# A change to a kernel

A Trainium2 kernel in raw Bass. Each change is traced through the code before it is run; then its result is given, and at the end why.

## The inputs

From the reference program:

~~~python
kernel_name = 'mk_hybrid_d1_jaxref_r8_079c1e'
~~~

The reference program's inputs, by name, type and shape:

~~~text
L0_attn_a_x: float32 [16, 512, 128]
L0_attn_a_norm_w: float32 [128]
L0_attn_a_in_proj_w: float32 [512, 128]
L0_attn_a_conv_w: float32 [256, 4]
L0_attn_a_conv_b: float32 [256]
L0_attn_a_x_proj_w: float32 [40, 256]
L0_attn_a_dt_w: float32 [256, 8]
L0_attn_a_dt_b: float32 [256]
L0_attn_a_A_log: float32 [256, 16]
L0_attn_a_Dp: float32 [256]
L0_attn_a_out_proj_w: float32 [128, 256]
L0_attn_a_ff_w1: float32 [128, 128]
L0_attn_a_ff_b1: float32 [128]
L0_attn_a_ff_w2: float32 [128, 128]
L0_attn_a_ff_b2: float32 [128]
L0_attn_a_ff_ln_w: float32 [128]
L0_attn_a_ff_ln_b: float32 [128]
L0_attn_b_W_in: float32 [128, 128]
L0_attn_b_b_in: float32 [128]
L0_attn_b_B_mat: float32 [128, 16]
L0_attn_b_C_mat: float32 [16, 128]
L0_attn_b_W_B: float32 [128, 128]
L0_attn_b_b_B: float32 [128]
L0_attn_b_W_D: float32 [128, 128]
L0_attn_b_b_D: float32 [128]
L0_attn_b_W_out: float32 [128, 128]
L0_attn_b_b_out: float32 [128]
L0_attn_b_W_ig: float32 [128, 16]
L0_attn_b_b_ig: float32 [16]
L0_attn_b_W_fg: float32 [128, 16]
L0_attn_b_b_fg: float32 [16]
L0_attn_b_gamma: float32 [128]
L0_attn_b_beta: float32 [128]
L0_ffn_w_q: float32 [128, 1024]
L0_ffn_keys: float32 [8, 32, 2, 64]
L0_ffn_w_down: float32 [8192, 128]
L0_ffn_w_up: float32 [8192, 128]
~~~

## The kernel

This version passes the check below. Parts that the changes do not touch are left out, as marked.

~~~python
from contextlib import ExitStack
import concourse.bass as bass
from concourse import mybir
ALU = mybir.AluOpType
ACT = mybir.ActivationFunctionType
F32 = mybir.dt.float32
BF16 = mybir.dt.bfloat16
I32 = mybir.dt.int32
U32 = mybir.dt.uint32
AX_X = mybir.AxisListType.X
P = 128
NB, T = 16, 512
NT = T // P
DI = 256
NH = DI // P
NS = 16
NK = 4
DR = 8
HEADS, KEYS, DK = 8, 32, 64
GR = 2 * HEADS
SIM = GR * KEYS
EPS = 1e-5
EXP_AND_LN = "natural_log_exp_and_others"
GELU_AND_TANH = "gelu_and_others"
SILU = "silu_and_others"
SIGMOID = "sigmoid_and_others"
BC = 2 * NS
PART = (0, 64, 96)
DT0 = 32
IG, FG, BX = 0, 32, 64
NDA = 4
NBC = 3
NP = 4
NCR = 1
BUFFER = [n % NP for n in range(NS)]
HALF = NT // 2
SPREAD = [(0, 0)] + [x for n in range(NS) for x in ((0, n + 1), (1, n)) if x[1] < NS]
LEAD = 3
PRE, CORE, POST = "pre", "core", "post"
OFFSET = {PRE: 1, CORE: 0, POST: -1}
DEPTH = 4
LAST_ITERATION = NB - 1 + DEPTH
LOOP_FROM, LOOP_TO = 5, 15
TURN = 4 * NS
SLOTS = {
    "pe_turn_x": (PRE, (6,)),
    "pe_conv": (PRE, (15, 19, 22, 27)),
    "pe_xproj": (PRE, (30,)),
    "pe_dt": (PRE, (37, 44)),
    "pe_skip": (CORE, (25,)),
    "pe_out": (POST, (1,)),
    "pe_ff1": (POST, (2,)),
    "pe_ff2": (POST, (6,)),
    "pe_ln_a": (POST, (15,)),
    "pe_turn_e1": (POST, (25,)),
    "pe_sim_e1": (POST, (28, 36, 40, 44)),
    "pe_sum_e1": (POST, (89, 101)),
    "pe_turn_b": (POST, (111,)),
    "pe_xp": (POST, (115,)),
    "pe_gate": (POST, (116,)),
    "pe_y": (POST, (130,)),
    "pe_z": (POST, (134,)),
    "pe_ln_c": (POST, (145,)),
    "pe_turn_e2": (POST, (183,)),
    "pe_sim_e2": (POST, (186, 188, 193, 195)),
    "pe_sum_e2": (POST, (243, 250)),
    "act_rstd_x": (PRE, (0,)),
    "act_rms_x": (PRE, (1,)),
    "act_keep_x": (PRE, (16,)),
    "act_turn_x": (PRE, (14,)),
    "act_conv": (PRE, (21, 22, 30, 32)),
    "act_silu": (PRE, (33,)),
    "act_dbl": (PRE, (40,)),
    "act_soft": (PRE, (42, 47)),
    "act_split": (PRE, (41, 44)),
    "act_exp": (PRE, (47,)),
    "act_ln": (PRE, (48,)),
    "act_skip": (CORE, (1,)),
    "act_out": (POST, (1,)),
    "act_gelu": (POST, (11,)),
    "act_rstd_a": (POST, (19,)),
    "act_rstd_e1": (POST, (22,)),
    "act_turn_e1": (POST, (32,)),
    "act_gelu_e1": (POST, (77, 84)),
    "act_scale_e1": (POST, (87, 87, 88, 94)),
    "act_out_e1": (POST, (98, 106)),
    "act_rstd_b": (POST, (106,)),
    "act_turn_b": (POST, (112,)),
    "act_xp": (POST, (117,)),
    "act_gate": (POST, (125,)),
    "act_tanh": (POST, (136,)),
    "act_rstd_c": (POST, (145,)),
    "act_rstd_e2": (POST, (172,)),
# ... lines 94 to 101 left out
    "dve_x1": (POST, (20,)),
    "dve_stats_e1": (POST, (20,)),
    "dve_norm_e1": (POST, (26,)),
    "dve_top_e1": (POST, (37, 41, 48, 50)),
    "dve_index_e1": (POST, (41, 50)),
    "dve_dot_e1": (POST, (61, 71, 76, 80)),
    "dve_weigh_e1": (POST, (86, 86)),
    "dve_stats_b": (POST, (106,)),
    "dve_norm_b": (POST, (109,)),
    "dve_scan_b": (POST, (127,)),
    "dve_stats_c": (POST, (141,)),
    "dve_x3": (POST, (156,)),
    "dve_stats_e2": (POST, (172,)),
    "dve_norm_e2": (POST, (183,)),
    "dve_top_e2": (POST, (188, 192, 196, 200)),
    "dve_index_e2": (POST, (194, 203)),
    "dve_dot_e2": (POST, (215, 218, 224, 226)),
    "dve_weigh_e2": (POST, (234, 236)),
    "pool_rest": (PRE, (35,)),
    "pool_delta": (PRE, (48,)),
    "pool_x1": (POST, (0,)),
    "pool_x3": (POST, (113,)),
    "pool_fetch_e1": (POST, (37, 47, 51, 52)),
    "pool_fetch_e2": (POST, (197, 197, 214, 219)),
    "sp_xres": (POST, (17,)),
    "sp_store": (POST, (240,)),
}
LAST_SLOTS = {
    "pe_out": (POST, (0,)),
    "pe_ff1": (POST, (12,)),
    "pe_ff2": (POST, (14,)),
    "pe_ln_a": (POST, (14,)),
    "pe_turn_e1": (POST, (27,)),
    "pe_sim_e1": (POST, (28, 30, 40, 41)),
    "pe_sum_e1": (POST, (91, 99)),
    "pe_turn_b": (POST, (109,)),
    "pe_xp": (POST, (114,)),
# ... lines 139 to 188 left out
POOL_STATES = (1, 9, 11)
DVE_STATES = tuple(n for n in range(NS) if n not in POOL_STATES)
def offset(phase, slot):
    return OFFSET[phase] - slot // TURN
def due(stage, i, q, slot):
    phase, slots = SLOTS[stage]
    last = isinstance(i, int) and i >= NB and stage in LAST_SLOTS
    for k, own in enumerate(slots):
        new = LAST_SLOTS[stage][1][k] if last else own
        both = last and i == NB and new // TURN < own // TURN
        for x in (own, new) if both else (new,):
            o = offset(phase, x)
            assert -DEPTH <= o <= OFFSET[phase] and new // TURN <= own // TURN
            if x % TURN == slot and (not isinstance(i, int) or 0 <= i + o < NB):
                yield i + o, (q + o) % 2, k
def at(b, per, k=0):
    return b * per + (k + 1)
def later(b):
    return not (isinstance(b, int) and b == 0)
def second(b):
    return not (isinstance(b, int) and b < 2)
def phases(i):
    return {p for p, o in OFFSET.items() if p != POST and 0 <= i + o < NB}
def run_pipeline(eng, iteration):
    iteration(-1, 1, phases(-1))
    for i in range(LOOP_FROM):
        iteration(i, i % 2, phases(i))
    every = {PRE, CORE}
    with eng.Fori(LOOP_FROM, LOOP_TO - 1, 2) as i:
        iteration(i, LOOP_FROM % 2, every)
        iteration(i + 1, 1 - LOOP_FROM % 2, every)
    for i in range(LOOP_TO, LAST_ITERATION + 1):
        iteration(i, i % 2, phases(i))
def build(nc, A):
    with ExitStack() as ctx:
        def sb(name, shape, dt=F32):
            return ctx.enter_context(nc.sbuf_tensor(name, shape, dt))
        def sem(name):
            return ctx.enter_context(nc.semaphore(name))
        ident = sb("ident", [P, P])
        pick = sb("pick", [P, BC], BF16)
        w_taps = sb("w_taps", [P, NK, DI])
        w_res = sb("w_res", [P, DI])
        w_xproj = sb("w_xproj", [P, NH, P])
        w_dt = sb("w_dt", [P, DI])
        w_out = sb("w_out", [P, NH, P])
        w_ff1 = sb("w_ff1", [P, P])
        w_ff2, w_ff2_ln = sb("w_ff2", [P, P]), sb("w_ff2_ln", [P, P])
        w_xp = sb("w_xp", [P, P])
        w_gate = sb("w_gate", [P, P])
        w_c = sb("w_c", [P, P])
        w_d = sb("w_d", [P, P])
        w_y, w_y_ln = sb("w_y", [P, P]), sb("w_y_ln", [P, P])
        centre, centre_a, centre_c = (sb(n, [P, P]) for n in ("centre", "centre_a", "centre_c"))
        w_sim = sb("w_sim", [P, SIM])
        ln_b = sb("ln_b", [P, P])
        beta = sb("beta", [P, P])
        rank_rev = sb("rank_rev", [P, SIM], BF16)
        decay = sb("decay", [P, NH, NS])
        norm_w = sb("norm_w", [P, 1])
# ... lines 249 to 261 left out
        eps = sb("eps", [P, 1])
        idle_dve = sb("idle_dve", [P, 1])
        x_in = sb("x_in", [P, NT, P])
        xn0 = [sb(f"xn0_{q}", [P, NT, P]) for q in range(2)]
        xr = sb("xr", [P, NT, P])
        xrT = sb("xrT", [P, NK - 1 + T])
        ucs = [sb(f"ucs{q}", [P, 2 * NH, T]) for q in range(2)]
        dbl = sb("dbl", [P, T])
        split = [sb(f"split{q}", [P, T], BF16) for q in range(2)]
        soft = sb("soft", [P, NH, T])
        delta = [sb(f"delta{q}", [P, NH, T]) for q in range(2)]
        du = [sb(f"du{q}", [P, NH, T]) for q in range(2)]
        st0, mv0 = sb("st0", [P, NT, 6]), sb("mv0", [P, NT, 2])
        ln0, rs0, m20, rr0, s20 = (sb(n, [P, NT]) for n in ("ln0", "rs0", "m20", "rr0", "s20"))
        dA = sb("dA", [P, NDA, NH, T])
        hp = sb("hp", [P, NP, NH, T])
        c_row = sb("c_row", [P, NCR, T])
        outT, h1T, x_res = (sb(n, [P, T]) for n in ("outT", "h1T", "x_res"))
        rest = soft[:, NH - 1, :]
        stA, mvA, lnA, rsA = sb("stA", [P, NT, 6]), sb("mvA", [P, NT, 2]), sb("lnA", [P, NT]), sb("rsA", [P, NT])
        stB, mvB, lnB, rsB = sb("stB", [P, NT, 6]), sb("mvB", [P, NT, 2]), sb("lnB", [P, NT]), sb("rsB", [P, NT])
        stC, mvC, lnC, rsC = sb("stC", [P, NT, 6]), sb("mvC", [P, NT, 2]), sb("lnC", [P, NT]), sb("rsC", [P, NT])
        x1 = [sb(f"x1_{q}", [P, NT, P]) for q in range(2)]
        x2 = sb("x2", [P, NT, P])
        x3 = [sb(f"x3_{q}", [P, NT, P]) for q in range(2)]
        xnb = sb("xnb", [P, NT, P])
        xnbT = sb("xnbT", [P, T])
        xpT, gates = (sb(n, [P, T]) for n in ("xpT", "gates"))
        off0 = sb("off0", [P, NT])
        class Experts:
            def __init__(self, n):
                self.xn = sb(f"xn{n}", [P, NT, P])
                self.xnT = sb(f"xnT{n}", [P, T])
                self.rows = sb(f"rows{n}", [P, NT, HEADS, 2 * P])
                self.st, self.mv = sb(f"st{n}", [P, NT, 6]), sb(f"mv{n}", [P, NT, 2])
                self.ln, self.rs = sb(f"ln{n}", [P, NT]), sb(f"rs{n}", [P, NT])
                self.top = sb(f"top{n}", [P, NT, GR])
# ... lines 299 to 326 left out
        bcast = [ctx.enter_context(nc.psum_tensor(f"bcast{k}", [P, 1, T], F32)) for k in range(NBC)]
        ysum = ctx.enter_context(nc.psum_tensor("ysum", [P, NH, T], F32))
        bank = [ctx.enter_context(nc.psum_tensor(f"bank{k}", [P, T], F32)) for k in range(3)]
        weights_in = sem("weights_in")
        cleared = sem("cleared")
        made = sem("made")
        folded = sem("folded")
        x_loaded = sem("x_loaded")
        p_stats = sem("p_stats")
        p_logged = sem("p_logged")
        p_rstd = sem("p_rstd")
        p_square = sem("p_square")
        p_scale = sem("p_scale")
        p_offset = sem("p_offset")
        p_kept = sem("p_kept")
        p_normed = sem("p_normed")
        p_turned = sem("p_turned")
        p_turned_sb = sem("p_turned_sb")
        conv_mm = sem("conv_mm")
        conv_sb = sem("conv_sb")
        silu_done = sem("silu_done")
        dbl_mm = sem("dbl_mm")
        dbl_sb = sem("dbl_sb")
        rest1 = sem("rest1")
        part2 = sem("part2")
        rest2 = sem("rest2")
        split_done = sem("split_done")
        dt_mm = sem("dt_mm")
        dt_sb = sem("dt_sb")
        dt_exp = sem("dt_exp")
        dt_log = sem("dt_log")
        delta_done = sem("delta_done")
        du_done = sem("du_done")
        decays = sem("decays")
        b_spread = sem("b_spread")
        c_spread = sem("c_spread")
        fed = sem("fed")
        scanned = sem("scanned")
        read_out = sem("read_out")
        c_kept = sem("c_kept")
        pool_read = sem("pool_read")
        y_sum = sem("y_sum")
        skip_scaled = sem("skip_scaled")
        y_gated = sem("y_gated")
# ... lines 371 to 416 left out
        def everywhere(row):
            return row.partition_broadcast(P)
# ... lines 419 to 431 left out
        padded_loads = [
# ... lines 433 to 435 left out
            (b_gate[FG:FG + NS, :], A["b_fg"]),
        ] + [(w_xproj[:, :, r:r + BC], A["xproj_t"][:, :, DR:DR + BC]) for r in PART]
        LOADS = len(loads) + len(padded_loads)
        with nc.Block() as setup:
            @setup.sync
            def _(sp):
                sp.dma_start(x_in[:], A["x"][0]).then_inc(x_loaded, 16)
                for dst, src in loads[0::2]:
                    sp.dma_start(dst, src).then_inc(weights_in, 16)
                sp.wait_ge(cleared, 1)
                for dst, src in padded_loads[0::2]:
                    sp.dma_start(dst, src).then_inc(weights_in, 16)
            @setup.gpsimd
            def _(pool):
                pool.memset(ident[:], 0.0).then_inc(made, 1)
                pool.wait_ge(made, 1)
                pool.affine_select(out=ident[:], in_=ident[:], compare_op=ALU.not_equal, fill=1.0, base=0,
                                   pattern=[[-1, P]], channel_multiplier=1).then_inc(made, 1)
                pool.iota(rank_i, pattern=[[0, GR], [-1, KEYS]], base=KEYS, channel_multiplier=0).then_inc(made, 1)
            @setup.vector
            def _(dve):
                for tile in (w_xproj, w_dt, w_gate, w_c, b_gate, gates, dA, xrT, split[0], split[1], dbl):
                    nc.vector.memset(tile[:], 0.0)
                nc.vector.memset(eps[:], EPS).then_inc(cleared, 1)
                dve.wait_ge(made, 3)
                nc.vector.tensor_copy(rank_rev[:], rank_i)
                dve.wait_ge(cleared, 1)
                nc.vector.tensor_tensor(pick[:], ident[:, 0:BC], ident[:, PART[1]:PART[1] + BC],
                                        ALU.add).then_inc(cleared, 1)
                dve.wait_ge(cleared, 2)
                nc.vector.tensor_tensor(pick[:], pick[:], ident[:, PART[2]:PART[2] + BC], ALU.add)
                dve.wait_ge(weights_in, 16 * LOADS)
                nc.vector.tensor_scalar(in_t, in_t, norm_w[:, 0:1], None, ALU.mult).then_inc(cleared, 1)
                dve.wait_ge(cleared, 3)
                nc.vector.tensor_copy(w_res[:], in_t[:, DI:2 * DI])
                for k in range(NK):
                    nc.vector.tensor_tensor(w_taps[:, k, :], in_t[:, 0:DI], taps[:, k, :], ALU.mult)
                nc.vector.tensor_tensor(b_xpy[:], b_xp[:], b_y[:], ALU.add)
                dve.wait_ge(folded, 1)
                nc.vector.tensor_copy(w_sim[:], bank[0][:])
                nc.vector.tensor_copy(w_gate[:, BX:BX + NS], bank[1][:, 0:NS])
                nc.vector.tensor_copy(b_bx[0:NS, :], bank[1][0:NS, NS:NS + 1]).then_inc(cleared, 1)
                dve.wait_ge(folded, 2)
                nc.vector.tensor_tensor(b_ff1[:], b_ff1[:], bank[2][:, 0:1], ALU.subtract)
                nc.vector.tensor_tensor(b_d[:], b_d[:], bank[2][:, 1:2], ALU.subtract)
                nc.vector.tensor_tensor(b_gate[0:FG + NS, :], b_gate[0:FG + NS, :], bank[2][0:FG + NS, 2:3], ALU.subtract)
                nc.vector.tensor_tensor(b_bx[0:NS, :], b_bx[0:NS, :], bank[2][BX:BX + NS, 2:3],
                                        ALU.subtract).then_inc(cleared, 1)
                nc.vector.tensor_reduce(means[:, 0:1], w_ff2[:], AX_X, ALU.add)
                nc.vector.tensor_reduce(means[:, 1:2], w_y[:], AX_X, ALU.add)
                nc.vector.tensor_scalar(centre[:], ident[:], 1.0 / P, None, ALU.subtract).then_inc(cleared, 1)
                dve.wait_ge(cleared, 6)
                nc.vector.tensor_scalar(means, means, 1.0 / P, None, ALU.mult).then_inc(cleared, 1)
                dve.wait_ge(cleared, 7)
                nc.vector.tensor_scalar(w_ff2[:], w_ff2[:], means[:, 0:1], None, ALU.subtract)
                nc.vector.tensor_scalar(w_y[:], w_y[:], means[:, 1:2], None, ALU.subtract).then_inc(cleared, 1)
                dve.wait_ge(cleared, 8)
                nc.vector.tensor_tensor(centre_a[:], centre[:], ln_w, ALU.mult)
                nc.vector.tensor_tensor(centre_c[:], centre[:], gamma, ALU.mult)
                nc.vector.tensor_tensor(w_ff2_ln[:], w_ff2[:], ln_w, ALU.mult)
                nc.vector.tensor_tensor(w_y_ln[:], w_y[:], gamma, ALU.mult).then_inc(cleared, 1)
            @setup.scalar
            def _(act):
                for dst, src in loads[1::2]:
                    act.dma_start(dst, src).then_inc(weights_in, 16)
                act.wait_ge(cleared, 1)
                for dst, src in padded_loads[1::2]:
                    act.dma_start(dst, src).then_inc(weights_in, 16)
                act.wait_ge(weights_in, 16 * LOADS)
                nc.scalar.activation(decay[:], decay[:], ACT.Exp).then_inc(p_scale, 1)
                act.wait_ge(p_scale, 1)
                nc.scalar.mul(decay[:], decay[:], -1.0).then_inc(p_scale, 1)
            @setup.tensor
            def _(pe):
# ... lines 510 to 514 left out
                nc.tensor.matmul(bank[1][0:NS, NS:NS + 1], b_mat[:], b_wb[:], start=True, stop=True,
                                 skip_group_check=True).then_inc(folded, 1)
                nc.tensor.matmul(bank[2][:, 0:1], w_ff1[:], b_ff2[:], start=True, stop=True, skip_group_check=True)
                nc.tensor.matmul(bank[2][:, 1:2], w_d[:], b_y[:], start=True, stop=True, skip_group_check=True)
                pe.wait_ge(cleared, 4)
                nc.tensor.matmul(bank[2][:, 2:3], w_gate[:], b_y[:], start=True, stop=True,
                                 skip_group_check=True).then_inc(folded, 1)
        P_SCALE0 = 2
        def multiplied(c, n):
            if n in POOL_STATES:
                return pool_read, at(c, len(POOL_STATES), POOL_STATES.index(n))
            return read_out, at(c, len(DVE_STATES), DVE_STATES.index(n))
        def spread_used(c, k):
            w, n = SPREAD[k]
            if w == 0:
                return fed, at(c, NS, n)
            if n in POOL_STATES:
                return c_kept, at(c, len(POOL_STATES), POOL_STATES.index(n))
            return multiplied(c, n)
# ... lines 534 to 557 left out
        def _(pe):
            busy, half_done = {}, set()
            def claim(k, i):
                assert k not in half_done
                if k in busy:
                    s, per, nth, off = busy[k]
                    pe.wait_ge(s, at(i + off, per, nth))
            def fill(k, i, m, stage, step, s, per, nth=0):
                phase, slots = SLOTS[stage]
                busy[k] = (s, per, nth, m - i if isinstance(i, int) else offset(phase, slots[step]))
            def turn(k, src, s):
                for t in range(NT):
                    mm = nc.tensor.transpose(bank[k][:, t * P:(t + 1) * P], src[:, t, :], ident[:])
                mm.then_inc(s, 1)
            def token_major(k, src, weight, rest_of, centring, s):
                for t in range(NT):
                    tok = slice(t * P, (t + 1) * P)
                    nc.tensor.matmul(bank[k][:, tok], src[:, tok], weight[:], start=True, stop=False,
                                     skip_group_check=True)
                    mm = nc.tensor.matmul(bank[k][:, tok], rest_of[:, tok], centring[:], start=False,
                                          stop=True, skip_group_check=True)
                mm.then_inc(s, 1)
            def experts_sim(e, k, i, m, stage, t):
                claim(k, i)
                if t == 0:
                    pe.wait_ge(e.turned_sb, at(m, 1))
                nc.tensor.matmul(bank[k][:], e.xnT[:, t * P:(t + 1) * P], w_sim[:], start=True,
                                 stop=True).then_inc(e.sim, 1)
                fill(k, i, m, stage, t, e.masked, NT, t)
            def experts_sum(e, k, i, m, stage, half, residual):
# ... lines 588 to 604 left out
            def iteration(i, q, has):
# ... lines 606 to 609 left out
                def spread(c, part, k):
                    w, n = SPREAD[k]
                    if k == 0:
                        pe.wait_ge(split_done, at(c, 1))
                    if k >= NBC:
                        pe.wait_ge(*spread_used(c, k - NBC))
                    elif later(c):
                        pe.wait_ge(*spread_used(c - 1, max(x for x in range(2 * NS) if x % NBC == k)))
                    r = w * NS + n
                    nc.tensor.matmul(bcast[k % NBC][:, 0, :], pick[:, r:r + 1].to_broadcast([P, P]), part[:],
                                     start=True, stop=True).then_inc((b_spread, c_spread)[w], 1)
                for slot in range(TURN):
                    n, part = divmod(slot, TURN // NS)
# ... lines 623 to 642 left out
                    for m, r, _ in due("pe_turn_x", i, q, slot):
                        claim(0, i)
                        pe.wait_ge(p_normed, at(m, 1))
                        turn(0, xr, p_turned)
                        fill(0, i, m, "pe_turn_x", 0, p_turned_sb, 1)
                    for m, r, k in due("pe_conv", i, q, slot):
                        claim(0, i)
                        if k == 0:
                            pe.wait_ge(p_turned_sb, at(m, 1))
                        if k < NH:
                            for tap in range(NK):
                                mm = nc.tensor.matmul(bank[0][:], w_taps[:, tap, k * P:(k + 1) * P],
                                                      xrT[:, tap:tap + T], start=(tap == 0), stop=(tap == NK - 1))
                        else:
                            mm = nc.tensor.matmul(bank[0][:], w_res[:, (k - NH) * P:(k - NH + 1) * P],
                                                  xrT[:, NK - 1:NK - 1 + T], start=True, stop=True)
                        mm.then_inc(conv_mm, 1)
                        fill(0, i, m, "pe_conv", k, conv_sb, 2 * NH, k)
                    for m, r, _ in due("pe_xproj", i, q, slot):
                        claim(0, i)
                        pe.wait_ge(silu_done, at(m, 1))
                        for j in range(NH):
                            mm = nc.tensor.matmul(bank[0][:], w_xproj[:, j, :], ucs[r][:, j, :],
                                                  start=(j == 0), stop=(j == NH - 1))
                        mm.then_inc(dbl_mm, 1)
                        fill(0, i, m, "pe_xproj", 0, dbl_sb, 1)
                    for m, r, k in due("pe_dt", i, q, slot):
                        claim(0, i)
                        if k == 0:
                            pe.wait_ge(dbl_sb, at(m, 1))
                        nc.tensor.matmul(bank[0][:], w_dt[:, k * P:(k + 1) * P], dbl[:], start=True,
                                         stop=True).then_inc(dt_mm, 1)
                        fill(0, i, m, "pe_dt", k, dt_sb, NH, k)
                    for m, r, _ in due("pe_turn_e2", i, q, slot):
                        claim(0, i)
                        pe.wait_ge(e2.normed, at(m, 1))
                        turn(0, e2.xn, e2.turned)
                        fill(0, i, m, "pe_turn_e2", 0, e2.turned_sb, 1)
                    if PRE in has and slot == TURN - 1:
                        for k in range(1, NBC):
                            spread(b[PRE], split[1 - q], k)
                    for m, r, _ in due("pe_out", i, q, slot):
                        claim(1, i)
                        pe.wait_ge(y_gated, at(m, 1))
                        pe.wait_ge(p_kept, at(m, 1))
                        for j in range(NH):
                            nc.tensor.matmul(bank[1][:], w_out[:, j, :], ucs[r][:, j, :], start=(j == 0),
                                             stop=False, skip_group_check=True)
                        for t in range(NT):
                            mm = nc.tensor.matmul(bank[1][:, t * P:(t + 1) * P], xn0[r][:, t, :], ident[:],
                                                  start=False, stop=True, skip_group_check=True)
                        mm.then_inc(a_out, 1)
                        fill(1, i, m, "pe_out", 0, a_out_sb, 1)
                    for m, r, _ in due("pe_ff1", i, q, slot):
                        claim(1, i)
                        pe.wait_ge(a_out_sb, at(m, 1))
                        nc.tensor.matmul(bank[1][:], w_ff1[:], outT[:], start=True, stop=True).then_inc(a_h1, 1)
                        fill(1, i, m, "pe_ff1", 0, a_h1_sb, 1)
                    for m, r, _ in due("pe_ff2", i, q, slot):
# ... lines 702 to 732 left out
                    for m, r, _ in due("pe_xp", i, q, slot):
                        claim(2, i)
                        pe.wait_ge(b_turned_sb, at(m, 1))
                        nc.tensor.matmul(bank[2][:], w_xp[:], xnbT[:], start=True, stop=True).then_inc(b_xp_mm, 1)
                        fill(2, i, m, "pe_xp", 0, b_xp_sb, 1)
                    for m, r, _ in due("pe_gate", i, q, slot):
                        claim(2, i)
                        pe.wait_ge(b_xp_sb, at(m, 1))
                        nc.tensor.matmul(bank[2][:], w_gate[:], xpT[:], start=True, stop=True).then_inc(b_gate_mm, 1)
                        fill(2, i, m, "pe_gate", 0, b_fed, 1)
                    for m, r, _ in due("pe_y", i, q, slot):
                        claim(2, i)
                        nc.tensor.matmul(bank[2][:], w_d[:], xpT[:], start=True, stop=False)
                        pe.wait_ge(b_scanned, at(m, 1))
                        nc.tensor.matmul(bank[2][:], w_c[:], gates[:], start=False, stop=True).then_inc(b_y_mm, 1)
                        fill(2, i, m, "pe_y", 0, b_y_sb, 1)
                    for m, r, k in due("pe_sum_e2", i, q, slot):
# ... lines 750 to 752 left out
        def _(act):
            table = [None]
            def needs(name):
                if table[0] != name:
                    act.preload_act_table_set(name)
                    table[0] = name
            def inverse_root(var, ln, out, logged, ln_at, done):
                nc.scalar.activation(ln[:], var, ACT.Ln, bias=eps[:, 0:1]).then_inc(logged, 1)
                act.wait_ge(logged, ln_at)
                nc.scalar.activation(out[:], ln[:], ACT.Exp, scale=-0.5).then_inc(done, 1)
            def normalise(dst, src, scale, offset, s):
                for t in range(NT):
                    op = nc.scalar.activation(dst[:, t, :], src[:, t, :], ACT.Identity, scale=scale[:, t:t + 1],
                                              bias=offset[:, t:t + 1])
                op.then_inc(s, 1)
            def tokens(k):
                return bank[k][:].rearrange("p (t d) -> p t d", t=NT)
            def experts_rstd(e, m):
                needs(EXP_AND_LN)
                act.wait_ge(e.stats, at(m, 2, 1))
                inverse_root(e.mv[:, :, 1], e.ln, e.rs, e.logged, at(m, 1), e.rstd)
            def experts_turned(e, k, m):
                act.wait_ge(e.turned, at(m, 1))
                nc.scalar.activation(e.xnT[:], bank[k][:], ACT.Copy).then_inc(e.turned_sb, 1)
            def experts_gelu(e, m, half):
                tiles = slice(half * HALF, (half + 1) * HALF)
                needs(GELU_AND_TANH)
                act.wait_ge(e.dotted, at(m, NT, (half + 1) * HALF - 1))
                nc.scalar.activation(e.act[:, tiles, :], e.dot[:, tiles, :], ACT.Gelu).then_inc(e.gelu, 1)
            def experts_out(e, k, dst, m, half):
                tiles = slice(half * HALF, (half + 1) * HALF)
                act.wait_ge(e.summed, at(m, 2, half))
                nc.scalar.activation(dst[:, tiles, :], tokens(k)[:, tiles, :], ACT.Copy).then_inc(e.added, 1)
            def experts_scale(e, m, t):
                if t % HALF == 0:
                    act.wait_ge(e.weighed, at(m, 2, t // HALF))
                for h in range(HEADS):
                    row = e.rows[:, t, h, P:2 * P]
                    op = nc.scalar.activation(row, row, ACT.Copy, scale=e.coef[:, t, h:h + 1])
                op.then_inc(e.scaled, 1)
            def iteration(i, q, has):
                b = {p: i + o for p, o in OFFSET.items()}
                def decays_of(n):
                    c = b[CORE]
                    needs(EXP_AND_LN)
                    if n == 0:
                        act.wait_ge(delta_done, at(c, 1))
                    if n >= NDA:
                        act.wait_ge(scanned, at(c, NS, n - NDA))
# ... lines 802 to 807 left out
                for slot in range(TURN):
                    n, part = divmod(slot, TURN // NS)
                    if CORE in has and part == 0:
                        for k in range(LEAD + 1) if n == 0 else [n + LEAD] if n + LEAD < NS else []:
                            decays_of(k)
                        if n in POOL_STATES:
# ... lines 814 to 819 left out
                            nc.scalar.activation(c_row[:, k % NCR, :], bcast[SPREAD.index((1, n)) % NBC][:, 0, :],
                                                 ACT.Copy).then_inc(c_kept, 1)
                    for m, r, _ in due("act_rstd_x", i, q, slot):
                        needs(EXP_AND_LN)
# ... lines 824 to 868 left out
                    for m, r, _ in due("act_turn_x", i, q, slot):
                        act.wait_ge(p_turned, at(m, 1))
                        nc.scalar.activation(xrT[:, NK - 1:NK - 1 + T], bank[0][:], ACT.Copy).then_inc(p_turned_sb, 1)
                    for m, r, k in due("act_conv", i, q, slot):
                        act.wait_ge(conv_mm, at(m, 2 * NH, k))
                        if k == 0 and second(m):
                            act.wait_ge(a_out, at(m - 2, 1))
                        if k < NH:
                            op = nc.scalar.activation(ucs[r][:, k, :], bank[0][:], ACT.Identity,
                                                      bias=conv_b[:, k:k + 1])
                        else:
                            op = nc.scalar.activation(ucs[r][:, k, :], bank[0][:], ACT.Copy)
                        op.then_inc(conv_sb, 1)
                    for m, r, _ in due("act_silu", i, q, slot):
                        needs(SILU)
                        act.wait_ge(conv_sb, at(m, 2 * NH, 2 * NH - 1))
                        nc.scalar.activation(ucs[r][:], ucs[r][:], ACT.Silu).then_inc(silu_done, 1)
                    for m, r, _ in due("act_dbl", i, q, slot):
                        act.wait_ge(dbl_mm, at(m, 1))
                        nc.scalar.activation(dbl[:], bank[0][:], ACT.Copy)
                        nc.scalar.activation(split[r][:], bank[0][:], ACT.Copy).then_inc(dbl_sb, 1)
                    for m, r, k in due("act_soft", i, q, slot):
                        act.wait_ge(dt_mm, at(m, NH, k))
                        if k == 0 and later(m):
                            act.wait_ge(delta_done, at(m - 1, 1))
                        if k == NH - 1:
                            act.wait_ge(split_done, at(m, 1))
                        nc.scalar.activation(soft[:, k, :], bank[0][:], ACT.Abs, bias=dt_b[:, k:k + 1])
                        nc.scalar.activation(delta[r][:, k, :], bank[0][:], ACT.Relu,
                                             bias=dt_b[:, k:k + 1]).then_inc(dt_sb, 1)
                    for m, r, k in due("act_split", i, q, slot):
                        act.wait_ge((rest1, rest2)[k], at(m, 1))
                        nc.scalar.activation(split[r][PART[k + 1]:, :], rest[PART[k + 1]:],
                                             ACT.Copy).then_inc((part2, split_done)[k], 1)
                    for m, r, _ in due("act_exp", i, q, slot):
                        needs(EXP_AND_LN)
                        act.wait_ge(dt_sb, at(m, NH, NH - 1))
                        nc.scalar.activation(soft[:], soft[:], ACT.Exp, scale=-1.0).then_inc(dt_exp, 1)
                    for m, r, _ in due("act_ln", i, q, slot):
                        needs(EXP_AND_LN)
                        act.wait_ge(dt_exp, at(m, 1))
                        nc.scalar.activation(soft[:], soft[:], ACT.Ln, bias=1.0).then_inc(dt_log, 1)
                    for m, r, t in due("act_scale_e1", i, q, slot):
                        experts_scale(e1, m, t)
                    for m, r, k in due("act_out_e1", i, q, slot):
                        if k == 0 and later(m):
                            act.wait_ge(x3_done, at(m - 1, 1))
                        experts_out(e1, 2, x2, m, k)
                    for m, r, _ in due("act_rstd_b", i, q, slot):
                        needs(EXP_AND_LN)
                        act.wait_ge(b_stats, at(m, 2, 1))
                        inverse_root(mvB[:, :, 1], lnB, rsB, b_logged, at(m, 1), b_rstd)
                    for m, r, _ in due("act_turn_b", i, q, slot):
                        act.wait_ge(b_turned, at(m, 1))
                        nc.scalar.activation(xnbT[:], bank[2][:], ACT.Copy).then_inc(b_turned_sb, 1)
                    for m, r, _ in due("act_xp", i, q, slot):
                        act.wait_ge(b_xp_mm, at(m, 1))
# ... lines 926 to 945 left out
        def _(dve):
            def statistics(src, st, mv, s, base):
                for t in range(NT):
                    op = nc.vector.bn_stats(st[:, t, :], src[:, t, :])
                op.then_inc(s, 1)
                dve.wait_ge(s, base)
                nc.vector.memset(idle_dve[:], 0.0)
                for t in range(NT):
                    op = nc.vector.bn_aggr(mv[:, t, :], st[:, t, :])
                op.then_inc(s, 1)
            def tokens(k):
                return bank[k][:].rearrange("p (t d) -> p t d", t=NT)
            def negative_mean(out, mv, scale, s):
                nc.vector.scalar_tensor_tensor(out=out[:], in0=mv[:, :, 0], scalar=-1.0, in1=scale[:],
                                               op0=ALU.mult, op1=ALU.mult).then_inc(s, 1)
            def normalise(dst, src, mv, scale, s):
                for t in range(NT):
                    op = nc.vector.tensor_scalar(dst[:, t, :], src[:, t, :], mv[:, t, 0:1], scale[:, t:t + 1],
                                                 ALU.subtract, ALU.mult)
                op.then_inc(s, 1)
            def residual(dst, k, scale, rest_of, s):
                for t in range(NT):
                    op = nc.vector.scalar_tensor_tensor(out=dst[:, t, :], in0=tokens(k)[:, t, :],
                                                        scalar=scale[:, t:t + 1], in1=rest_of[:, t, :],
                                                        op0=ALU.mult, op1=ALU.add)
                op.then_inc(s, 1)
# ... lines 972 to 984 left out
            def experts_index(e, n, half):
                tiles = slice(half * HALF, (half + 1) * HALF)
                dve.wait_ge(e.masked, at(n, NT, (half + 1) * HALF - 1))
                nc.vector.tensor_tensor(e.mask[:], e.mask[:], rank_rev[:].unsqueeze(1).to_broadcast([P, HALF, SIM]),
                                        ALU.mult).then_inc(e.picks, 1)
                dve.wait_ge(e.picks, at(n, 8, 4 * half))
                ranks = e.mask[:].rearrange("p t (g k) -> p (t g) k", g=GR)
# ... lines 992 to 997 left out
                nc.vector.scalar_tensor_tensor(out=e.code[:, tiles, :], in0=e.rank[:, tiles, 0:HEADS],
                                               scalar=-float(KEYS), in1=e.rank[:, tiles, HEADS:GR], op0=ALU.mult,
                                               op1=ALU.subtract).then_inc(e.picks, 1)
                dve.wait_ge(e.picks, at(n, 8, 4 * half + 3))
                nc.vector.tensor_tensor(e.score[:, tiles, :], e.top[:, tiles, 0:HEADS], e.top[:, tiles, HEADS:GR],
# ... lines 1003 to 1005 left out
            def experts_dot(e, n, t):
                dve.wait_ge(e.fetched[t], (n + 1) * (16 * HEADS))
                for h in range(HEADS):
                    row = e.rows[:, t, h, 0:P]
                    op = nc.vector.tensor_tensor_reduce(row, row, e.xn[:, t, :], 1.0, 0.0, ALU.mult, ALU.add,
                                                        e.dot[:, t, h:h + 1])
                op.then_inc(e.dotted, 1)
            def experts_weigh(e, n, half):
                tiles = slice(half * HALF, (half + 1) * HALF)
                dve.wait_ge(e.gelu, at(n, 2, half))
                nc.vector.scalar_tensor_tensor(out=e.coef[:, tiles, :], in0=e.score[:, tiles, :], scalar=0.0,
                                               in1=e.act[:, tiles, :], op0=ALU.max,
                                               op1=ALU.mult).then_inc(e.weighed, 1)
            def iteration(i, q, has):
                b = {p: i + o for p, o in OFFSET.items()}
                def spread_tile(w, n):
                    return bcast[SPREAD.index((w, n)) % NBC][:].to_broadcast([P, NH, T])
                def feed(c, src, n):
                    if n == 0:
                        dve.wait_ge(du_done, at(c, 1))
                    dve.wait_ge(b_spread, at(c, NS, n))
                    before = [k for k in range(n) if BUFFER[k] == BUFFER[n]]
                    if before:
                        dve.wait_ge(y_sum, at(c, NS, before[-1]))
                    elif later(c):
                        dve.wait_ge(y_sum, at(c - 1, NS, max(k for k in range(NS) if BUFFER[k] == BUFFER[n])))
                    nc.vector.tensor_tensor(hp[:, BUFFER[n], :, :], src[:], spread_tile(0, n),
                                            ALU.mult).then_inc(fed, 1)
                for slot in range(TURN):
                    n, part = divmod(slot, TURN // NS)
                    if CORE in has and part == 0:
# ... lines 1037 to 1040 left out
                        nc.vector.tensor_tensor_scan(flat, dA[:, n % NDA, :, :].rearrange("p a b -> p (a b)"), flat,
                                                     0.0, ALU.mult, ALU.add).then_inc(scanned, 1)
                    if CORE in has and part == 1 and n + 1 < NS:
                        feed(b[CORE], du[q], n + 1)
                    if CORE in has and part == 2 and n in DVE_STATES:
# ... lines 1046 to 1048 left out
                        dve.wait_ge(scanned, at(c, NS, n))
                        nc.vector.tensor_tensor(state, state, spread_tile(1, n), ALU.mult).then_inc(read_out, 1)
                    for m, r, _ in due("dve_norm_x", i, q, slot):
                        dve.wait_ge(p_rstd, at(m, 2, 1))
                        nc.vector.tensor_tensor(s20[:], rs0[:], rr0[:], ALU.mult).then_inc(p_scale, 1)
                        dve.wait_ge(p_scale, P_SCALE0 + at(m, 1))
                        if later(m):
# ... lines 1056 to 1110 left out
                    for m, r, _ in due("dve_square_x", i, q, slot):
                        dve.wait_ge(p_rstd, at(m, 2, 0))
                        nc.vector.tensor_tensor(m20[:], mv0[:, :, 1], rs0[:], ALU.mult).then_inc(p_square, 1)
                        negative_mean(off0, mv0, rs0, p_offset)
                        dve.wait_ge(p_square, at(m, 2, 0))
                        nc.vector.tensor_tensor(m20[:], m20[:], rs0[:], ALU.mult).then_inc(p_square, 1)
                    for m, r, k in due("dve_weigh_e1", i, q, slot):
                        experts_weigh(e1, m, k)
# ... lines 1119 to 1126 left out
                    for m, r, _ in due("dve_scan_b", i, q, slot):
                        dve.wait_ge(b_gate_sb, at(m, 1))
                        nc.vector.scalar_tensor_tensor(out=gates[IG:IG + NS, :], in0=bank[2][BX:BX + NS, :],
                                                       scalar=b_bx[0:NS, 0:1], in1=gates[IG:IG + NS, :],
                                                       op0=ALU.add, op1=ALU.mult).then_inc(b_fed, 1)
                        dve.wait_ge(b_fed, at(m, 1))
                        nc.vector.tensor_tensor_scan(gates[IG:IG + NS, :], gates[FG:FG + NS, :], gates[IG:IG + NS, :],
                                                     0.0, ALU.mult, ALU.add).then_inc(b_scanned, 1)
                    for m, r, k in due("dve_weigh_e2", i, q, slot):
                        experts_weigh(e2, m, k)
                if PRE in has:
                    feed(b[PRE], du[1 - q], 0)
                if CORE in has:
                    c = b[CORE]
                    dve.wait_ge(y_sum, at(c, NS, NS - 1))
                    nc.vector.tensor_tensor(ucs[q][:, 0:NH, :], ysum[:], ucs[q][:, NH:2 * NH, :],
                                            ALU.mult).then_inc(y_gated, 1)
            run_pipeline(dve, iteration)
        @block.gpsimd
        def _(pool):
            def fetch(e, n, t):
                if t % HALF == 0:
                    pool.wait_ge(e.indexed, at(n, 2, t // HALF))
                    if later(n):
                        pool.wait_ge(e.summed, at(n - 1, 2, t // HALF))
                    pool.sem_inc(e.opened, 1)
                for h in range(HEADS):
                    pool.indirect_dma_start(
                        e.rows[:, t, h, :], None, A["experts"],
                        bass.IndirectOffsetOnAxis(ap=e.index[:, t, h:h + 1], axis=0)).then_inc(e.fetched[t], 16)
            def iteration(i, q, has):
                b = {p: i + o for p, o in OFFSET.items()}
                for slot in range(TURN):
                    n, part = divmod(slot, TURN // NS)
                    if CORE in has and part == 0 and n in POOL_STATES:
                        c, k = b[CORE], POOL_STATES.index(n)
                        pool.wait_ge(scanned, at(c, NS, n))
                        pool.wait_ge(c_kept, at(c, len(POOL_STATES), k))
                        state = hp[:, BUFFER[n], :, :]
                        pool.tensor_tensor(state, state,
                                           c_row[:, k % NCR, :].unsqueeze(1).to_broadcast([P, NH, T]),
                                           ALU.mult).then_inc(pool_read, 1)
                    for m, r, _ in due("pool_x1", i, q, slot):
                        rows = x_res[:].rearrange("p (t d) -> p t d", t=NT)
                        pool.wait_ge(xres_loaded, (m + 1) * 16)
                        pool.tensor_tensor(rows, rows, ln_b[:].unsqueeze(1).to_broadcast([P, NT, P]),
                                           ALU.add).then_inc(a_shift, 1)
                    for m, r, _ in due("pool_x3", i, q, slot):
                        pool.wait_ge(e1.added, at(m, 2, 1))
                        pool.wait_ge(b_turned, at(m, 1))
                        pool.tensor_tensor(xnb[:], x2[:], beta[:].unsqueeze(1).to_broadcast([P, NT, P]),
                                           ALU.add).then_inc(c_shift, 1)
                    for m, r, _ in due("pool_rest", i, q, slot):
                        if later(m):
                            pool.wait_ge(delta_done, at(m - 1, 1))
                        pool.wait_ge(dbl_sb, at(m, 1))
                        pool.tensor_tensor(rest, dbl[:], split[r][:], ALU.subtract).then_inc(rest1, 1)
                        pool.wait_ge(part2, at(m, 1))
                        pool.tensor_tensor(rest, rest, split[r][:], ALU.subtract).then_inc(rest2, 1)
                    for m, r, _ in due("pool_delta", i, q, slot):
                        pool.wait_ge(dt_log, at(m, 1))
                        pool.tensor_tensor(delta[r][:], delta[r][:], soft[:], ALU.add).then_inc(delta_done, 1)
                        pool.wait_ge(delta_done, at(m, 1))
                        if second(m):
                            pool.wait_ge(fed, at(m - 2, NS, NS - 1))
                        pool.tensor_tensor(du[r][:], delta[r][:], ucs[r][:, 0:NH, :], ALU.mult).then_inc(du_done, 1)
                    for m, r, t in due("pool_fetch_e2", i, q, slot):
                        fetch(e2, m, t)
                    for m, r, t in due("pool_fetch_e1", i, q, slot):
                        fetch(e1, m, t)
            run_pipeline(pool, iteration)
def kernel(**inputs):
    import numpy as np
    import concourse.bacc as bacc
    from concourse.bass_utils import run_bass_kernel_spmd
    def a(name):
        return np.asarray(inputs["L0_attn_a_" + name])
    def b(name):
        return np.asarray(inputs["L0_attn_b_" + name])
    def f(name):
        return np.asarray(inputs["L0_ffn_" + name])
    def halves(v):
        return v.reshape(NH, P, -1).transpose(1, 0, 2)
# ... lines 1210 to 1235 left out
    tensors = {k: nc.dram_tensor("in_" + k, v.shape, mybir.dt.from_np(v.dtype), kind="ExternalInput").ap()
               for k, v in data.items()}
    tensors["x"] = tensors["x"].rearrange("b (t p) d -> b p t d", p=P)
    y = nc.dram_tensor("y", (NB, T, P), F32, kind="ExternalOutput").ap()
# ... lines 1240 to 1243 left out
~~~

## The check

Each version is built for the chip and then run in the instruction-level simulator with its race detector on. The run must end, and the outputs must be finite and agree with the reference within bounds. A version can fail by a data race, a semaphore race, a deadlock, NaN or inf, wrong values, a read of memory that it has not written, or a refusal by the build. The simulator fills memory that was never written with NaN and refuses most reads of bytes that still belong to an earlier tile.

## Change 1, to the kernel above

~~~diff
--- before.py
+++ after.py
@@ -46,7 +46,8 @@
     "pe_turn_x": (PRE, (6,)),
     "pe_conv": (PRE, (15, 19, 22, 27)),
     "pe_xproj": (PRE, (30,)),
-    "pe_dt": (PRE, (37, 44)),
+    "pe_rest": (PRE, (41, 42)),
+    "pe_dt": (PRE, (43, 45)),
     "pe_skip": (CORE, (25,)),
     "pe_out": (POST, (1,)),
     "pe_ff1": (POST, (2,)),
@@ -71,8 +72,8 @@
     "act_conv": (PRE, (21, 22, 30, 32)),
     "act_silu": (PRE, (33,)),
     "act_dbl": (PRE, (40,)),
-    "act_soft": (PRE, (42, 47)),
-    "act_split": (PRE, (41, 44)),
+    "act_soft": (PRE, (43, 47)),
+    "act_split": (PRE, (41, 42)),
     "act_exp": (PRE, (47,)),
     "act_ln": (PRE, (48,)),
     "act_skip": (CORE, (1,)),
@@ -117,7 +118,6 @@
     "dve_index_e2": (POST, (194, 203)),
     "dve_dot_e2": (POST, (215, 218, 224, 226)),
     "dve_weigh_e2": (POST, (234, 236)),
-    "pool_rest": (PRE, (35,)),
     "pool_delta": (PRE, (48,)),
     "pool_x1": (POST, (0,)),
     "pool_x3": (POST, (113,)),
@@ -227,6 +227,7 @@
             return ctx.enter_context(nc.semaphore(name))
         ident = sb("ident", [P, P])
         pick = sb("pick", [P, BC], BF16)
+        minus = sb("minus", [P, P], BF16)
         w_taps = sb("w_taps", [P, NK, DI])
         w_res = sb("w_res", [P, DI])
         w_xproj = sb("w_xproj", [P, NH, P])
@@ -277,7 +278,6 @@
         hp = sb("hp", [P, NP, NH, T])
         c_row = sb("c_row", [P, NCR, T])
         outT, h1T, x_res = (sb(n, [P, T]) for n in ("outT", "h1T", "x_res"))
-        rest = soft[:, NH - 1, :]
         stA, mvA, lnA, rsA = sb("stA", [P, NT, 6]), sb("mvA", [P, NT, 2]), sb("lnA", [P, NT]), sb("rsA", [P, NT])
         stB, mvB, lnB, rsB = sb("stB", [P, NT, 6]), sb("mvB", [P, NT, 2]), sb("lnB", [P, NT]), sb("rsB", [P, NT])
         stC, mvC, lnC, rsC = sb("stC", [P, NT, 6]), sb("mvC", [P, NT, 2]), sb("lnC", [P, NT]), sb("rsC", [P, NT])
@@ -347,9 +347,8 @@
         silu_done = sem("silu_done")
         dbl_mm = sem("dbl_mm")
         dbl_sb = sem("dbl_sb")
-        rest1 = sem("rest1")
+        rest_mm = sem("rest_mm")
         part2 = sem("part2")
-        rest2 = sem("rest2")
         split_done = sem("split_done")
         dt_mm = sem("dt_mm")
         dt_sb = sem("dt_sb")
@@ -459,6 +458,7 @@
                 nc.vector.memset(eps[:], EPS).then_inc(cleared, 1)
                 dve.wait_ge(made, 3)
                 nc.vector.tensor_copy(rank_rev[:], rank_i)
+                nc.vector.tensor_scalar(minus[:], ident[:], -1.0, None, ALU.mult)
                 dve.wait_ge(cleared, 1)
                 nc.vector.tensor_tensor(pick[:], ident[:, 0:BC], ident[:, PART[1]:PART[1] + BC],
                                         ALU.add).then_inc(cleared, 1)
@@ -666,6 +666,11 @@
                                                   start=(j == 0), stop=(j == NH - 1))
                         mm.then_inc(dbl_mm, 1)
                         fill(0, i, m, "pe_xproj", 0, dbl_sb, 1)
+                    for m, r, k in due("pe_rest", i, q, slot):
+                        claim(0, i)
+                        nc.tensor.matmul(bank[0][:], minus[:], split[r][:], start=False, stop=True,
+                                         skip_group_check=True).then_inc(rest_mm, 1)
+                        fill(0, i, m, "pe_rest", k, (part2, split_done)[k], 1)
                     for m, r, k in due("pe_dt", i, q, slot):
                         claim(0, i)
                         if k == 0:
@@ -887,19 +892,17 @@
                         act.wait_ge(dbl_mm, at(m, 1))
                         nc.scalar.activation(dbl[:], bank[0][:], ACT.Copy)
                         nc.scalar.activation(split[r][:], bank[0][:], ACT.Copy).then_inc(dbl_sb, 1)
+                    for m, r, k in due("act_split", i, q, slot):
+                        act.wait_ge(rest_mm, at(m, 2, k))
+                        nc.scalar.activation(split[r][PART[k + 1]:, :], bank[0][PART[k + 1]:, :],
+                                             ACT.Copy).then_inc((part2, split_done)[k], 1)
                     for m, r, k in due("act_soft", i, q, slot):
                         act.wait_ge(dt_mm, at(m, NH, k))
                         if k == 0 and later(m):
                             act.wait_ge(delta_done, at(m - 1, 1))
-                        if k == NH - 1:
-                            act.wait_ge(split_done, at(m, 1))
                         nc.scalar.activation(soft[:, k, :], bank[0][:], ACT.Abs, bias=dt_b[:, k:k + 1])
                         nc.scalar.activation(delta[r][:, k, :], bank[0][:], ACT.Relu,
                                              bias=dt_b[:, k:k + 1]).then_inc(dt_sb, 1)
-                    for m, r, k in due("act_split", i, q, slot):
-                        act.wait_ge((rest1, rest2)[k], at(m, 1))
-                        nc.scalar.activation(split[r][PART[k + 1]:, :], rest[PART[k + 1]:],
-                                             ACT.Copy).then_inc((part2, split_done)[k], 1)
                     for m, r, _ in due("act_exp", i, q, slot):
                         needs(EXP_AND_LN)
                         act.wait_ge(dt_sb, at(m, NH, NH - 1))
@@ -1176,13 +1179,6 @@
                         pool.wait_ge(b_turned, at(m, 1))
                         pool.tensor_tensor(xnb[:], x2[:], beta[:].unsqueeze(1).to_broadcast([P, NT, P]),
                                            ALU.add).then_inc(c_shift, 1)
-                    for m, r, _ in due("pool_rest", i, q, slot):
-                        if later(m):
-                            pool.wait_ge(delta_done, at(m - 1, 1))
-                        pool.wait_ge(dbl_sb, at(m, 1))
-                        pool.tensor_tensor(rest, dbl[:], split[r][:], ALU.subtract).then_inc(rest1, 1)
-                        pool.wait_ge(part2, at(m, 1))
-                        pool.tensor_tensor(rest, rest, split[r][:], ALU.subtract).then_inc(rest2, 1)
                     for m, r, _ in due("pool_delta", i, q, slot):
                         pool.wait_ge(dt_log, at(m, 1))
                         pool.tensor_tensor(delta[r][:], delta[r][:], soft[:], ALU.add).then_inc(delta_done, 1)
~~~

### Trace

1. The diff, hunk by hunk.
- `SLOTS`: adds `pe_rest` (PRE, 41 and 42), moves `pe_dt` from 37/44 to 43/45, `act_soft` from 42/47 to 43/47, and `act_split` from 41/44 to 41/42. It drops `pool_rest`.
- Buffers: adds `minus` [128,128] BF16 (256 bytes per partition). It drops `rest`, the alias of `soft[:, 1, :]`.
- Semaphores: `rest1` and `rest2` go and `rest_mm` arrives.
- Setup: DVE writes `minus = ident * -1.0`.
- PE: two matmuls `minus` x `split[r]` into `bank[0]` with `start=False`.
- ACT: `act_split` now reads `bank[0]` and stands before `act_soft`, which loses its `split_done` wait.
- Pool: the `pool_rest` block is removed with its waits on `delta_done`, `dbl_sb` and `part2`.

2. Setup. Is `ident` finished when `minus` is computed? `dve.wait_ge(made, 3)` stands two lines above. Pool raises `made` by memset, affine_select and iota, so the count of 3 needs all three. `minus` is written on DVE ahead of the later `cleared` increments, beside `rank_rev`, and the only reader is PE in the main block. The values -1 and -0 are exact in BF16. Growth is 256 bytes.

3. Operands. `minus[:]` is a [128,128] stationary operand and `split[r][:]` a [128,512] moving one, both BF16 in SBUF. The output is fp32 [128,512], which is 2048 bytes, one bank. ACT reads `bank[0][64:, :]` and `bank[0][96:, :]` into the same SBUF partitions. 64 and 96 are quadrant starts, and ScalarE may read PSUM. All are legal.

4. Does `start=False` really add to the xproj result? `pe_xproj` runs `start=(j == 0)` and then j=1 over all 128 partitions and 512 columns, setting every written bit of bank 0. The Trainium skill's PSUM page states that a matmul without `first_mm` adds where the bit is set, that `last_mm` clears nothing, and that ACT accesses do not touch the bits. The first addition therefore gives dbl - hi. `skip_group_check=True` is given for reopening the closed group.

5. Is anything else put into bank 0 between slots 30 and 42? Printed PE users are `pe_turn_x` (6), `pe_conv` (15 to 27), `pe_xproj` (30), `pe_dt` (now 43, 45) and `pe_turn_e2` (183 mod 64 = 55). `pe_sim_e2` falls at 58, 60, 1 and 3. `pe_sim_e1` falls at 28, 36, 40 and 44, and its call is left out. Bank 2 is held by `pe_sum_e1` from 25 to 37 (`experts_out(e1, 2, ...)`), and the omitted region lies between the bank 1 and bank 2 groups. Bank 1 is thus the likely place, but the call itself is not printed.

6. The arithmetic. k=0 leaves r1 = dbl - hi in every row. ACT writes bf16(r1) to `split` rows 64 to 127. k=1 subtracts the updated `split`: rows 96 to 127 become r1 - mid, which ACT rounds into `split[96:]`. Rows 0 to 63 lose hi a second time, but no printed line reads them before `pe_dt` overwrites the bank. The old Pool code computed the same three parts. The products with -1 are exact and accumulation is fp32.

7. Order within one batch, m=0 in iteration -1. `pe_xproj` does `fill(... dbl_sb, 1)`, so `claim` at slot 41 waits `dbl_sb` >= 1. The second ACT copy raises it, and ScalarE is strict FIFO, so both bank reads and the `split` write precede. The matmul raises `rest_mm` to 1; ACT waits `at(0,2,0)` = 1, writes rows 64 on, and raises `part2` to 1. PE at 42 claims on `part2` >= 1 and raises `rest_mm` to 2. ACT waits 2 and raises `split_done` to 1. `pe_dt` at 43 claims on `split_done` >= 1. ACT overwrites `split` only after the matmul reading it completed, and PE overwrites bank 0 only after ACT read it.

8. Later batches. For m=7, `rest_mm` waits are 15 and 16, and `part2` and `split_done` are 8. For m=15 they are 31, 32 and 16. Inside `Fori`, `fill` takes `offset(PRE, 41)` = 1, so `at(i + 1, 1, 0)` is right. Each of these semaphores has one incrementing engine.

9. Removed waits. Was `split_done` in `act_soft` still needed? It protected the alias in `soft[:, 1, :]`, which is gone. The previous batch's Pool reads of `soft` are covered by `act.wait_ge(delta_done, at(m - 1, 1))`, kept at k=0. `pool_delta` waits `dt_log`, which follows the ACT writes of `delta`, `ucs` and `soft`. Its `du` write keeps the `fed` wait at m-2. `dbl` is now read only by `pe_dt`, which precedes the next batch's `dbl_mm` in PE order.

10. Can the new ACT-to-PE coupling lock up? ACT at 41/42 needs PE 41/42, which need ACT 40/41. PE at 40 (`pe_sim_e1`) may wait for DVE `dve_top_e1` at 41. That needs the earlier sim result, and the scan of n=10 needs decays issued at ACT slot 28. Code order inside slot 47 is `act_soft` then `act_exp`, which closes the ACT side there.

11. `pe_dt` k=1 at 45 now stands behind `pe_sim_e1` t=3 at 44, which may wait for DVE slot 48. The scan of n=12 needs decays from ACT slot 36, while ACT stalls on `dt_mm` only at 47. No cycle appears in the printed lines.

12. Does a `bcast` wait on PE close a cycle? `SPREAD` index 24 is (1, 11), whose release is `c_kept`, copied by ACT near slot 44. It gates spread 27 = (0, 14), wanted by DVE only at slot 53. Spread 23 needs (1, 9), copied near slot 36. The k=0 spread waits `split_done`, and were it before PE slot 42 it would hang. Its call is left out, but it also waits for index 30, (1, 14), read by DVE at slot 58, and that read needs PE's own spread of (1, 14), so a place ahead of that spread would hang as well. A late place is strongly suggested, though not printed.

13. Weighing. No printed line shows a fault. The riskiest new access is the accumulation into bank 0 while ACT reads it. It is closed by `claim(0, i)` on `dbl_sb`, `part2` and `split_done`, together with the persistent written bits. What remains is a deadlock through the unseen spread placement, or an unseen bank 0 user. The forecast is a pass.

Verdict before the run: it passes the check (chance of passing: 87 in 100).

### Result

The version passed the check.

## Why change 1 passed

A near version deadlocked:

~~~text
DeadlockException: Deadlock detected!
simulate(): machine quiescent with 19 timeline(s) still parked — deadlock:
  core 0 I-206: parked on SemWait { wait: SyncWait { sync_type: semaphore, id: 156, ant_name: Some("p_normed"), wait_mode: sem_ge_imm, wait_value: Some(2), wait_reg: None }, receive_overhead_ns: 0 }
  core 0 I-2933: parked on SemWait { wait: SyncWait { sync_type: semaphore, id: 167, ant_name: Some("dt_mm"), wait_mode: sem_ge_imm, wait_value: Some(1), wait_reg: None }, receive_overhead_ns: 8 }
[cut]
~~~

From that version to this one:

~~~diff
--- before.py
+++ after.py
@@ -73,5 +73,5 @@
     "act_silu": (PRE, (33,)),
     "act_dbl": (PRE, (40,)),
-    "act_soft": (PRE, (42, 47)),
+    "act_soft": (PRE, (43, 47)),
     "act_split": (PRE, (41, 42)),
     "act_exp": (PRE, (47,)),
@@ -893,4 +893,8 @@
                         nc.scalar.activation(dbl[:], bank[0][:], ACT.Copy)
                         nc.scalar.activation(split[r][:], bank[0][:], ACT.Copy).then_inc(dbl_sb, 1)
+                    for m, r, k in due("act_split", i, q, slot):
+                        act.wait_ge(rest_mm, at(m, 2, k))
+                        nc.scalar.activation(split[r][PART[k + 1]:, :], bank[0][PART[k + 1]:, :],
+                                             ACT.Copy).then_inc((part2, split_done)[k], 1)
                     for m, r, k in due("act_soft", i, q, slot):
                         act.wait_ge(dt_mm, at(m, NH, k))
@@ -900,8 +904,4 @@
                         nc.scalar.activation(delta[r][:, k, :], bank[0][:], ACT.Relu,
                                              bias=dt_b[:, k:k + 1]).then_inc(dt_sb, 1)
-                    for m, r, k in due("act_split", i, q, slot):
-                        act.wait_ge(rest_mm, at(m, 2, k))
-                        nc.scalar.activation(split[r][PART[k + 1]:, :], bank[0][PART[k + 1]:, :],
-                                             ACT.Copy).then_inc((part2, split_done)[k], 1)
                     for m, r, _ in due("act_exp", i, q, slot):
                         needs(EXP_AND_LN)
~~~

The easiest place to break is the loop between ACT and PE inside a batch. `pe_dt` k=0 does `claim(0, i)`, which waits for `split_done`, because `pe_rest` k=1 left that in `fill`. Only `act_split` k=1 raises `split_done`, on ACT. `act_soft` k=0, also on ACT, waits for `dt_mm`, which `pe_dt` raises. So `act_split` k=1 must stand ahead of `act_soft` k=0 in ACT's stream.

Here `"act_split": (PRE, (41, 42))` and `"act_soft": (PRE, (43, 47))` give that order, and the block order agrees. In the near version both fell in slot 42 with the `act_soft` block first. ACT stopped at `dt_mm` >= 1 (`at(0, 2, 0)`), before the copy that raises `split_done`, so PE never passed the claim for `pe_dt`. That is the message's `dt_mm` wait with value 1. The `p_normed` wait for 2 is likely a consequence; its issuer is not identified. The rule comes from the code: each engine issues these waits in program order. Either edit alone would also put `act_split` k=1 first; not run.

The sum in bank 0 holds because `pe_xproj` sets the written bits, and by the Trainium skill's PSUM page a later matmul without `first_mm` adds there.

On a chip. No chip run of this version is shown, and a pass in the simulator leaves that open.

The trace in hindsight. The forecast was right. Step 7 decided it: it runs the chain `dbl_sb`, `rest_mm`, `part2`, `split_done`, `pe_dt` in order. It did not ask where `act_soft` k=0 stands on ACT against `act_split` k=1, and step 10 names `act_soft` only at slot 47. Step 11 is false as worded in "ACT stalls on `dt_mm` only at 47": `act_soft` waits there at 43 (k=0) and 47 (k=1), and the k=0 wait, which stood at 42 in the near version, is the one that hung it. Step 5 is false in "from 25 to 37": `act_out_e1` k=1, which releases bank 2, stands at 106 mod 64 = 42. Steps 5 and 12 rested on left-out calls; the pass settles for the simulator the doubts over a bank 0 user and the spread placement.

To carry over. When a PSUM bank is handed back and forth between two engines in slots, list each engine's waits in issue order, including block order within one slot, and check that the increment the other engine needs is not behind a wait on that engine's next result.
